# Re-pacing the background weight quantisation: new staging places for w_down chunks, finer pump points in the prologue, and the last ticks moved into the first two main-loop iterations

A Trainium2 kernel in Tile, reviewed for correctness before it was run.

## The reference

~~~python
import numpy as np
import jax
import jax.numpy as jnp
def _softmax(x, axis=-1):
    return jax.nn.softmax(x, axis=axis)
def _gelu(x):
    return jax.nn.gelu(x, approximate=True)
def _silu(x):
    return jax.nn.silu(x)
def _sigmoid(x):
    return jax.nn.sigmoid(x)
def _layernorm(x, axis=-1, eps=1e-05):
    m = jnp.mean(x, axis=axis, keepdims=True)
    v = jnp.var(x, axis=axis, keepdims=True)
    return (x - m) / jnp.sqrt(v + eps)
def _scatter_add(tgt, idx, src, axis=0):
    return tgt.at[idx].add(src)
def _segment_sum(src, seg, n):
    return jax.ops.segment_sum(src, seg, n)
kernel_name = 'mk_xattn_ffn_d1_seqx_r2_9b4629'
def setup_inputs(seed: int=0):
    np.random.seed(seed)
    _w = jnp.asarray
    def _rec_inputs():
        import jax
        import jax.numpy as jnp
        _rk = jax.random.key(seed)
        x = -0.000125 + 0.9999 * jax.random.normal(jax.random.fold_in(_rk, 1), (8, 1024, 512), jnp.float32)
        _lenS = 1024 - jax.random.randint(jax.random.fold_in(_rk, 7), (8,), 0, max(1, 1024 // 4) + 1, jnp.int32)
        _lenS2 = 64 - jax.random.randint(jax.random.fold_in(_rk, 8), (8,), 0, max(1, 64 // 4) + 1, jnp.int32)
        _ctx_768P = jax.random.normal(jax.random.fold_in(_rk, 11), (8, 16, 384), jnp.float32)
        _ctx_768c = jax.random.dirichlet(jax.random.fold_in(_rk, 511), 0.3 * jnp.ones((16,), jnp.float32), (8, 64))
        _ctx_768t = jnp.einsum('bsk,bkd->bsd', _ctx_768c, _ctx_768P)
        _ctx_768t = _ctx_768t * jax.lax.rsqrt(jnp.mean(jnp.square(_ctx_768t)) + 1e-12) * 0.953939
        ctx_768 = 0.00272024 + 0.999456 * (_ctx_768t + 0.3 * jax.random.normal(jax.random.fold_in(_rk, 611), (8, 64, 384), jnp.float32))
        return (x, ctx_768)
    x, ctx_768 = _rec_inputs()
    def _L0_xattn_setup():
        import jax, jax.numpy as jnp
        import numpy as np
        QUERY_DIM = 512
        CONTEXT_DIM = 384
        HEADS = 8
        DIM_HEAD = 64
        INNER = HEADS * DIM_HEAD
        key = jax.random.key(seed)
        ks = jax.random.split(key, 7)
        B, S, L = (8, 2048, 77)
        x = jax.random.normal(ks[0], (B, S, QUERY_DIM), dtype=jnp.float32)
        context = jax.random.normal(ks[1], (B, L, CONTEXT_DIM), dtype=jnp.float32)
        Wq = jax.random.normal(ks[2], (QUERY_DIM, INNER), dtype=jnp.float32) * QUERY_DIM ** (-0.5)
        Wk = jax.random.normal(ks[3], (CONTEXT_DIM, INNER), dtype=jnp.float32) * CONTEXT_DIM ** (-0.5)
        Wv = jax.random.normal(ks[4], (CONTEXT_DIM, INNER), dtype=jnp.float32) * CONTEXT_DIM ** (-0.5)
        Wo = jax.random.normal(ks[5], (INNER, QUERY_DIM), dtype=jnp.float32) * INNER ** (-0.5)
        bo = jax.random.normal(ks[6], (QUERY_DIM,), dtype=jnp.float32) * 0.01
        return {'x': x, 'context': context, 'Wq': Wq, 'Wk': Wk, 'Wv': Wv, 'Wo': Wo, 'bo': bo}
    _L0_xattn_all = _L0_xattn_setup()
    _L0_xattn_in = {k: v for k, v in _L0_xattn_all.items() if k in ('Wq', 'Wk', 'Wv', 'Wo', 'bo')}
    del _L0_xattn_all
    def _L0_ffn_setup():
        import jax, jax.numpy as jnp
        import numpy as np
        HIDDEN = 512
        INNER = 2048
        def _weight_quant(w):
            scale = 1.0 / jnp.clip(jnp.mean(jnp.abs(w)), 1e-05)
            wq = jnp.clip(jnp.round(w * scale), -1.0, 1.0) / scale
            return w + jax.lax.stop_gradient(wq - w)
        def _act_quant(x):
            scale = 127.0 / jnp.clip(jnp.max(jnp.abs(x), axis=-1, keepdims=True), 1e-05)
            xq = jnp.clip(jnp.round(x * scale), -128.0, 127.0) / scale
            return x + jax.lax.stop_gradient(xq - x)
        def _bitlinear(x, w):
            return jnp.einsum('bsi,oi->bso', _act_quant(x), _weight_quant(w))
        key = jax.random.key(seed)
        k0, k1, k2, k3 = jax.random.split(key, 4)
        x = jax.random.normal(k0, (4, 1024, HIDDEN), dtype=jnp.float32)
        w_gate = jax.random.normal(k1, (INNER, HIDDEN), dtype=jnp.float32) / np.sqrt(HIDDEN)
        w_up = jax.random.normal(k2, (INNER, HIDDEN), dtype=jnp.float32) / np.sqrt(HIDDEN)
        w_down = jax.random.normal(k3, (HIDDEN, INNER), dtype=jnp.float32) / np.sqrt(INNER)
        return {'x': x, 'w_gate': w_gate, 'w_up': w_up, 'w_down': w_down}
    _L0_ffn_all = _L0_ffn_setup()
    _L0_ffn_in = {k: v for k, v in _L0_ffn_all.items() if k in ('w_gate', 'w_up', 'w_down')}
    del _L0_ffn_all
    return {'x': x, 'ctx_768': ctx_768, 'L0_xattn_Wq': _L0_xattn_in['Wq'], 'L0_xattn_Wk': _L0_xattn_in['Wk'], 'L0_xattn_Wv': _L0_xattn_in['Wv'], 'L0_xattn_Wo': _L0_xattn_in['Wo'], 'L0_xattn_bo': _L0_xattn_in['bo'], 'L0_ffn_w_gate': _L0_ffn_in['w_gate'], 'L0_ffn_w_up': _L0_ffn_in['w_up'], 'L0_ffn_w_down': _L0_ffn_in['w_down']}
def reference(x, ctx_768, L0_xattn_Wq, L0_xattn_Wk, L0_xattn_Wv, L0_xattn_Wo, L0_xattn_bo, L0_ffn_w_gate, L0_ffn_w_up, L0_ffn_w_down):
    import jax
    import jax.numpy as jnp
    def _L0_xattn_ref(x, context, Wq, Wk, Wv, Wo, bo):
        import jax, jax.numpy as jnp
        import numpy as np
        QUERY_DIM = 512
        CONTEXT_DIM = 384
        HEADS = 8
        DIM_HEAD = 64
        INNER = HEADS * DIM_HEAD
        B, S, _ = x.shape
        L = context.shape[1]
        scale = DIM_HEAD ** (-0.5)
        q = (x @ Wq).reshape(B, S, HEADS, DIM_HEAD).transpose(0, 2, 1, 3)
        k = (context @ Wk).reshape(B, L, HEADS, DIM_HEAD).transpose(0, 2, 1, 3)
        v = (context @ Wv).reshape(B, L, HEADS, DIM_HEAD).transpose(0, 2, 1, 3)
        attn = jnp.einsum('bhsd,bhld->bhsl', q, k) * scale
        attn = jax.nn.softmax(attn, axis=-1)
        out = jnp.einsum('bhsl,bhld->bhsd', attn, v)
        out = out.transpose(0, 2, 1, 3).reshape(B, S, INNER)
        return out @ Wo + bo
    def _L0_ffn_ref(x, w_gate, w_up, w_down):
        import jax, jax.numpy as jnp
        import numpy as np
        HIDDEN = 512
        INNER = 2048
        def _weight_quant(w):
            scale = 1.0 / jnp.clip(jnp.mean(jnp.abs(w)), 1e-05)
            wq = jnp.clip(jnp.round(w * scale), -1.0, 1.0) / scale
            return w + jax.lax.stop_gradient(wq - w)
        def _act_quant(x):
            scale = 127.0 / jnp.clip(jnp.max(jnp.abs(x), axis=-1, keepdims=True), 1e-05)
            xq = jnp.clip(jnp.round(x * scale), -128.0, 127.0) / scale
            return x + jax.lax.stop_gradient(xq - x)
        def _bitlinear(x, w):
            return jnp.einsum('bsi,oi->bso', _act_quant(x), _weight_quant(w))
        gate = jax.nn.silu(_bitlinear(x, w_gate))
        up = _bitlinear(x, w_up)
        return _bitlinear(gate * up, w_down)
    x = x + _L0_xattn_ref(_layernorm(x, axis=-1), ctx_768, L0_xattn_Wq, L0_xattn_Wk, L0_xattn_Wv, L0_xattn_Wo, L0_xattn_bo)
    x = x + _L0_ffn_ref(_layernorm(x, axis=-1), L0_ffn_w_gate, L0_ffn_w_up, L0_ffn_w_down)
    return x
_drawn_inputs = setup_inputs
def setup_inputs(seed=0):
    import zlib
    import numpy as np
    out = dict(_drawn_inputs(seed))
    spreads = {}
    factors = {'L0_xattn_bo': 5.807}
    for name, (base, spread) in spreads.items():
        noise = np.random.default_rng([zlib.crc32(name.encode()), seed]).standard_normal(out[name].shape)
        drawn = base * np.exp(spread * noise) if base else spread * noise
        out[name] = jnp.asarray(drawn.astype(out[name].dtype))
    for name, factor in factors.items():
        out[name] = (out[name] * factor).astype(out[name].dtype)
    return out
~~~

## The kernel before

This version passed the check below.

~~~python
from contextlib import ExitStack
import concourse.bass as bass
import concourse.tile as tile
from concourse import mybir
from concourse.bass import ts
from concourse.masks import make_identity
from concourse._compat import with_exitstack
F32 = mybir.dt.float32
BF16 = mybir.dt.bfloat16
U16 = mybir.dt.uint16
AF = mybir.ActivationFunctionType
ALU = mybir.AluOpType
AX = mybir.AxisListType
PSUM = bass.MemoryType.PSUM
ET = mybir.EngineType
ALL = {ET.PE, ET.Activation, ET.DVE, ET.Pool, ET.SP}
P = 128
HEADS = 8
EPS = 1e-5
CLIP = 1e-5
MAGIC = 12582912.0
@with_exitstack
def xattn_ffn_kernel(
    ctx: ExitStack,
    tc: tile.TileContext,
    x: bass.AP,
    context: bass.AP,
    w_q: bass.AP,
    w_k: bass.AP,
    w_v: bass.AP,
    w_o: bass.AP,
    b_o: bass.AP,
    w_gate: bass.AP,
    w_up: bass.AP,
    w_down: bass.AP,
    out: bass.AP,
):
    nc = tc.nc
    B, S, D = x.shape
    L, C = context.shape[1:]
    FF = w_gate.shape[0]
    ND = D // P
    NC = C // P
    NF = FF // P
    NS = FF // 512
    BL = B * L
    NT = S // P
    NQ = NT // 2
    NU = B * NT
    LEAD = 6
    HALF = FF // 2
    assert D == 512 and L * 2 == P and D == HEADS * 64 and BL == 512
    const = ctx.enter_context(tc.tile_pool(name="const", bufs=1))
    apool = ctx.enter_context(tc.tile_pool(name="apool", bufs=1))
    small = ctx.enter_context(tc.tile_pool(name="small", bufs=4))
    fpool = ctx.enter_context(tc.tile_pool(name="fpool", bufs=2))
    ps_m = ctx.enter_context(tc.tile_pool(name="ps_m", bufs=2, space=PSUM))
    ps_g = ctx.enter_context(tc.tile_pool(name="ps_g", bufs=6, space=PSUM))
    ctx.enter_context(tc.manual_schedule(engines=ALL))
    def product(name):
        return ps_m.tile([P, 512], F32, tag="mm", name=name)
    def bank(name):
        return ps_g.tile([P, 512], F32, tag="gu", name=name)
    def transposed(name):
        return bank(name).rearrange("p (n m) -> p n m", n=ND)
    ident = const.tile([P, P], F32, name="ident")
    make_identity(nc, ident)
    ones = const.tile([P, P], F32, name="ones")
    nc.vector.memset(ones, 1.0)
    magic = const.tile([P, 1], F32, name="magic")
    nc.vector.memset(magic, MAGIC)
    neg_half = const.tile([P, 1], F32, name="neg_half")
    nc.gpsimd.memset(neg_half, -0.5)
    wq_t = const.tile([P, ND, D], F32, name="wq_t")
    wo_sb = const.tile([P, ND, D], F32, name="wo_sb")
    bo_sb = const.tile([P, D], F32, name="bo_sb")
    k_t = const.tile([P, ND, BL], F32, name="k_t")
    v_t = const.tile([P, ND, BL], F32, name="v_t")
    wg_t = const.tile([P, NF, ND, P], BF16, name="wg_t")
    arena = const.tile([P, 2 * ND * FF], BF16, name="arena")
    wu_t = arena[:, : ND * FF].rearrange("p (n c f) -> p n c f", n=NF, c=ND)
    wd_t = arena[:, ND * FF :].rearrange("p (f d) -> p f d", f=NF)
    score_rooms = [const.tile([P, ND, 512], F32, name=f"score_w_{i}") for i in range(3)]
    value_rooms = [const.tile([P, ND, D], F32, name=f"value_w_{i}") for i in range(3)]
    x_room = const.tile([P, 10 * D], F32, name="x_room")
    ln_room = const.tile([P, 4 * D], F32, name="ln_room")
    room = const.tile([P, 6 * D * 2], F32, name="room")
    h_rooms = [room[:, ts(i, 2 * D)] for i in range(3)]
    hq_rooms = [room[:, 6 * D + i * D :][:, :D].bitcast(BF16) for i in range(2)]
    hq_t_rooms = [
        room[:, 8 * D + 2 * i * D :][:, : 2 * D].bitcast(BF16).rearrange("p (f t) -> p f t", f=NF)
        for i in range(2)
    ]
    w_step = const.tile([P, 3], F32, name="w_step")
    w_scale = const.tile([P, 3], F32, name="w_scale")
    x_in = x.rearrange("b (p q r) d -> b q p r d", p=P, q=NQ)
    x_out = out.rearrange("b (p q r) d -> b q p r d", p=P, q=NQ)
    x_tiles = {}
    def load_x(pair):
        t = x_room[:, ts(pair % 5, 2 * D)].rearrange("p (r d) -> p r d", r=2)
        nc.sync.dma_start(out=t, in_=x_in[pair // NQ, pair % NQ])
        x_tiles[pair] = t
    def x_tile(i):
        return x_tiles[i // 2][:, i % 2, :]
    at = 0
    def early(*shape):
        nonlocal at
        n = 2 * shape[0] * shape[1]
        t = arena[:, at : at + n].bitcast(F32).rearrange("p (n d) -> p n d", n=shape[0])
        at += n
        return t
    wk_sb = early(NC, D)
    wv_sb = early(NC, D)
    ctx_t = early(NC, BL)
    ctx_sb = early(BL // P, C)
    wq_sb = early(ND, D)
    nc.sync.dma_start(
        out=ctx_sb,
        in_=context.rearrange("b l c -> (b l) c").rearrange("(n p) c -> p n c", p=P),
    )
    nc.sync.dma_start(out=wk_sb, in_=w_k.rearrange("(n p) d -> p n d", p=P))
    nc.sync.dma_start(out=wq_sb, in_=w_q.rearrange("(n p) d -> p n d", p=P))
    load_x(0)
    nc.sync.dma_start(out=wv_sb, in_=w_v.rearrange("(n p) d -> p n d", p=P))
    def transpose_context(c):
        pt = transposed(f"ctx_tp_{c}")
        for n in range(BL // P):
            nc.tensor.transpose(pt[:, n, :], ctx_sb[:, n, ts(c, P)], ident)
        nc.vector.tensor_copy(ctx_t[:, c, :], pt.rearrange("p n m -> p (n m)"))
    early_cols, late_cols = slice(0, 2 * L), slice(2 * L, BL)
    def project_context(w_sb, to, name, j, cols):
        pm = bank(f"{name}_{j}")[:, : cols.stop - cols.start]
        for c in range(NC):
            nc.tensor.matmul(
                pm, lhsT=w_sb[:, c, ts(j, P)], rhs=ctx_t[:, c, cols],
                start=(c == 0), stop=(c == NC - 1),
            )
        nc.scalar.copy(to[:, j, cols], pm)
    def transpose_wq(j):
        pt = transposed(f"wq_tp_{j}")
        for n in range(ND):
            nc.tensor.transpose(pt[:, n, :], wq_sb[:, n, ts(j, P)], ident)
        row = pt.rearrange("p n m -> p (n m)")
        st = small.tile([P, 6], F32, tag="st", name=f"st_wq_{j}")
        nc.vector.bn_stats(st, row)
        mv = small.tile([P, 2], F32, tag="mv", name=f"mv_wq_{j}")
        nc.vector.bn_aggr(mv, st)
        nc.vector.tensor_scalar(wq_t[:, j, :], row, mv[:, 0:1], None, ALU.subtract)
    score_w, value_w = {}, {}
    def make_score_w(two, c, evacuate=nc.vector.tensor_copy):
        if c == 0:
            for b in (2 * two, 2 * two + 1):
                score_w[b] = score_rooms[b % 3]
        pm = [bank(f"score_ps_{two}_{c}_{h}") for h in range(2)]
        for j in range(ND):
            for h in range(2):
                rows = slice(64 * h, 64 * h + 64)
                nc.tensor.matmul(
                    pm[h][:, ts(j, P)], lhsT=wq_t[rows, j, ts(c, P)],
                    rhs=k_t[rows, j, ts(two, 2 * L)], start=True, stop=True,
                )
        for h in range(2):
            frm = pm[h].rearrange("p (j b l) -> p b j l", j=ND, b=2)
            for b in range(2):
                to = score_w[2 * two + b][:, c, :].rearrange("p (j h l) -> p h j l", j=ND, h=2)
                evacuate(to[:, h], frm[:, b])
    def make_value_w(two, j, evacuate=nc.vector.tensor_copy):
        if j == 0:
            for b in (2 * two, 2 * two + 1):
                value_w[b] = value_rooms[b % 3]
        pm = [bank(f"value_ps_{two}_{j}_{h}") for h in range(2)]
        for h in range(2):
            rows = slice(64 * h, 64 * h + 64)
            nc.tensor.matmul(
                pm[h], lhsT=v_t[rows, j, ts(two, 2 * L)], rhs=wo_sb[rows, j, :],
                start=True, stop=True,
            )
        for h in range(2):
            for b in range(2):
                to = value_w[2 * two + b][64 * h : 64 * h + 64, j, :]
                frm = pm[h][64 * b : 64 * b + 64, :]
                if j == 0 and h == 0:
                    nc.vector.tensor_tensor(to, frm, bo_sb[64 * b : 64 * b + 64, :], ALU.add)
                else:
                    (nc.scalar.copy, evacuate)[h](to, frm)
    def norm_stats(src, name, gain):
        st = small.tile([P, 6], F32, tag="st", name=f"st_{name}")
        nc.vector.bn_stats(st, src)
        mv = small.tile([P, 2], F32, tag="mv", name=f"mv_{name}")
        nc.vector.bn_aggr(mv, st)
        ve = small.tile([P, 1], F32, tag="ve", name=f"ve_{name}")
        nc.gpsimd.tensor_scalar(ve, mv[:, 1:2], EPS, gain, ALU.add, ALU.mult)
        rs = small.tile([P, 1], F32, tag="rs", name=f"rs_{name}")
        nc.gpsimd.tensor_tensor(rs, ve, neg_half, ALU.pow)
        return mv, rs
    def act_scale(am, steps, name):
        step = small.tile([P, 1], F32, tag="step", name=f"step_{name}")
        nc.vector.tensor_scalar(step, am, CLIP, 1.0 / 127.0, ALU.max, ALU.mult)
        scale = small.tile([P, 1], F32, tag="scale", name=f"scale_{name}")
        nc.vector.reciprocal(scale, step)
        dq = small.tile([P, 2], F32, tag="dq", name=f"dq_{name}")
        n = steps.shape[1]
        nc.vector.tensor_scalar(dq[:, :n], steps, step, None, ALU.mult)
        return scale, dq
    def split(src, name):
        halves = apool.tile([P, 2, D], U16, tag=f"{name[0]}2", name=f"split_{name}")
        nc.gpsimd.tensor_copy(halves, src.bitcast(U16).rearrange("p (d h) -> p h d", h=2))
        halves_t = apool.tile([P, 2 * ND, P], U16, tag=f"{name[0]}2_t", name=f"split_t_{name}")
        nc.sync.dma_start_transpose(out=halves_t, in_=halves.rearrange("p h d -> p (h d)"))
        return halves_t
    def join(copy, halves_t, name):
        whole = apool.tile([P, ND, P], F32, tag=f"{name[0]}_t", name=f"{name[0]}_t_{name}")
        copy(
            whole.rearrange("p c t -> p (c t)").bitcast(U16).rearrange("p (m h) -> p h m", h=2),
            halves_t.rearrange("p (h c) t -> p h (c t)", h=2),
        )
        return whole
    class Attention:
        def __init__(self, i):
            self.i, self.b, self.name = i, i // NT, f"a{i}"
        def transpose_x(self):
            self.x = x_tile(self.i)
            pt = transposed(f"x_tp_{self.name}")
            for c in range(ND):
                nc.tensor.transpose(pt[:, c, :], self.x[:, ts(c, P)], ident)
            self.x_t = apool.tile([P, ND, P], F32, tag="x_t", name=f"x_t_{self.name}")
            nc.scalar.copy(self.x_t, pt)
        def split_x(self):
            self.x = x_tile(self.i)
            self.x2_t = split(self.x, f"x_{self.name}")
        def join_x(self):
            self.x_t = join(nc.scalar.copy, self.x2_t, f"x_{self.name}")
        def split_p(self):
            self.p2_t = split(self.p.rearrange("p h l -> p (h l)"), f"p_{self.name}")
        def join_p(self):
            self.p_t = join(nc.gpsimd.tensor_copy, self.p2_t, f"p_{self.name}")
        def stats(self):
            _, self.rs = norm_stats(x_tile(self.i), self.name, 64.0)
        def scores(self, chunks):
            if chunks[0] == 0:
                self.pm = product(f"scores_{self.name}")
            for c in chunks:
                nc.tensor.matmul(
                    self.pm, lhsT=self.x_t[:, c, :], rhs=score_w[self.b][:, c, :],
                    start=(c == 0), stop=(c == ND - 1),
                )
        def softmax(self, between=None):
            pm = self.pm.rearrange("p (h l) -> p h l", h=HEADS)
            mx = small.tile([P, HEADS], F32, tag="mx", name=f"mx_{self.name}")
            nc.vector.tensor_reduce(mx, pm, AX.X, ALU.max)
            self.p = apool.tile([P, HEADS, L], F32, tag="p", name=f"p_{self.name}", bufs=2)
            p = self.p
            nc.vector.tensor_tensor(
                p, pm, mx.unsqueeze(2).to_broadcast([P, HEADS, L]), ALU.subtract
            )
            nc.scalar.activation(p, p, AF.Exp, scale=self.rs)
            if between:
                between()
            sm = small.tile([P, HEADS], F32, tag="sm", name=f"sm_{self.name}")
            nc.vector.tensor_reduce(sm, p, AX.X, ALU.add)
            rc = small.tile([P, HEADS], F32, tag="rc", name=f"rc_{self.name}")
            nc.vector.reciprocal(rc, sm)
            nc.gpsimd.tensor_tensor(
                p, p, rc.unsqueeze(2).to_broadcast([P, HEADS, L]), ALU.mult
            )
        def transpose_p(self):
            pt = transposed(f"p_tp_{self.name}")
            p = self.p.rearrange("p h l -> p (h l)")
            for j in range(ND):
                nc.tensor.transpose(pt[:, j, :], p[:, ts(j, P)], ident)
            self.p_t = apool.tile([P, ND, P], F32, tag="p_t", name=f"p_t_{self.name}")
            nc.scalar.copy(self.p_t, pt)
        def output(self, chunks):
            if chunks[0] == 0:
                self.pm = product(f"attn_{self.name}")
            for j in chunks:
                nc.tensor.matmul(
                    self.pm, lhsT=self.p_t[:, j, :], rhs=value_w[self.b][:, j, :],
                    start=(j == 0), stop=(j == ND - 1),
                )
        def residual(self):
            nc.vector.tensor_tensor(self.x, self.pm, self.x, ALU.add)
    class FeedForward:
        def __init__(self, i):
            self.i, self.name = i, f"f{i}"
        def stats(self):
            self.x = x_tile(self.i)
            self.mv, self.rs = norm_stats(self.x, self.name, 1.0)
        def normalise(self):
            self.ln = ln_room[:, ts(self.i % 2, D)]
            nc.vector.tensor_scalar(
                self.ln, self.x, self.mv[:, 0:1], self.rs, ALU.subtract, ALU.mult
            )
        def scale_x(self):
            am = small.tile([P, 1], F32, tag="am", name=f"am_x_{self.name}")
            nc.vector.tensor_reduce(am, self.ln, AX.X, ALU.max, apply_absolute_value=True)
            self.scale, self.dq = act_scale(am, w_step[:, 0:2], f"x_{self.name}")
        def quantise_x(self):
            ln = self.ln
            nc.scalar.activation(ln, ln, AF.Identity, bias=magic, scale=self.scale)
            xq = fpool.tile([P, D], BF16, tag="xq", name=f"xq_{self.name}")
            nc.gpsimd.tensor_scalar(xq, ln, -MAGIC, 1.0, ALU.add, ALU.mult)
            self.xq_t = fpool.tile([P, ND, P], BF16, tag="xq_t", name=f"xq_t_{self.name}")
            nc.sync.dma_start_transpose(out=self.xq_t, in_=xq)
        def gate_up(self, s):
            if s == 0:
                self.h, self.ps = [], {}
                self.am = small.tile([P, 2], F32, tag="am_h", name=f"am_h_{self.name}")
            if s % 2 == 0:
                self.h.append(h_rooms[(2 * self.i + s // 2) % 3])
            pg = bank(f"g_{self.name}_{s}")
            pu = bank(f"u_{self.name}_{s}")
            for ps, w_t in ((pg, wg_t), (pu, wu_t)):
                for c in range(ND):
                    nc.tensor.matmul(
                        ps, lhsT=self.xq_t[:, c, :], rhs=w_t[:, ts(s, 4), c, :],
                        start=(c == 0), stop=(c == ND - 1),
                    )
            self.ps[s] = pg, pu
        def intermediate(self, s):
            pg, pu = self.ps[s]
            h = self.h[s // 2]
            sg = ln_room[:, 2 * D + s % 2 * D :][:, :D]
            nc.scalar.activation(sg, pg, AF.Silu, scale=self.dq[:, 0:1])
            nc.vector.scalar_tensor_tensor(
                h[:, ts(s % 2, 512)], pu, self.dq[:, 1:2], sg, ALU.mult, ALU.mult
            )
            if s % 2 == 1:
                nc.vector.tensor_reduce(
                    self.am[:, s // 2 : s // 2 + 1], h, AX.X, ALU.max, apply_absolute_value=True
                )
        def scale_h(self):
            am = small.tile([P, 1], F32, tag="am", name=f"am_{self.name}")
            nc.vector.tensor_reduce(am, self.am, AX.X, ALU.max)
            self.scale, self.dq = act_scale(am, w_step[:, 2:3], f"h_{self.name}")
        def quantise_h(self):
            self.hq_t = hq_t_rooms[self.i % 2]
            for i in range(2):
                h = self.h[i]
                nc.scalar.activation(h, h, AF.Identity, bias=magic, scale=self.scale)
                hq = hq_rooms[i]
                nc.gpsimd.tensor_scalar(hq, h, -MAGIC, 1.0, ALU.add, ALU.mult)
                nc.sync.dma_start_transpose(out=self.hq_t[:, ts(i, NF // 2), :], in_=hq)
        def output(self):
            pm = product(f"down_{self.name}")
            for f in range(NF):
                nc.tensor.matmul(
                    pm, lhsT=self.hq_t[:, f, :], rhs=wd_t[:, f, :],
                    start=(f == 0), stop=(f == NF - 1),
                )
            nc.vector.scalar_tensor_tensor(
                self.x, pm, self.dq[:, 0:1], self.x, ALU.mult, ALU.add
            )
            if self.i % 2 == 1:
                pair = self.i // 2
                nc.sync.dma_start(out=x_out[pair // NQ, pair % NQ], in_=x_tiles[pair])
    weights = [(w_gate, wg_t), (w_up, wu_t), (w_down, wd_t)]
    chunks = {}
    spare = [room[:, ts(i, 2048)] for i in range(3)]
    spare += [t.rearrange("p c d -> p (c d)") for t in (score_rooms[2], value_rooms[2], wq_sb)]
    spare += [x_room[:, 6 * D :], ln_room]
    places = {0: (0, 1, 2, 3), 1: (4, 5, 6, 7), 2: (0, 1, 2, 3)}
    def load_chunk(i, c):
        w = weights[i][0]
        t = spare[places[i][c]]
        if i < 2:
            nc.sync.dma_start(
                out=t.rearrange("p (n d) -> p n d", d=D),
                in_=w[ts(c, 4 * P), :].rearrange("(n p) d -> p n d", p=P),
            )
        else:
            nc.sync.dma_start(out=t, in_=w[ts(c, P), :])
        chunks[i, c] = t
    sums = [small.tile([P, 4], F32, tag=f"wsum_{i}", name=f"wsum_{i}", bufs=1) for i in range(3)]
    unused = arena[:, 6 * NC * D :][:, :2048]
    def chunk_sum(i, c, eng):
        t, to = chunks[i, c], sums[i][:, c : c + 1]
        if eng == "A":
            nc.scalar.activation(unused, t, AF.Abs, accum_out=to)
        else:
            nc.vector.tensor_reduce(to, t, AX.X, ALU.add, apply_absolute_value=True)
    def weight_scale(i):
        total = small.tile([P, 1], F32, tag="wtot", name=f"wtot_{i}")
        nc.vector.tensor_reduce(total, sums[i], AX.X, ALU.add)
        pm = product(f"wtot_ps_{i}")
        nc.tensor.matmul(pm[:, 0:1], lhsT=ones, rhs=total, start=True, stop=True)
        nc.vector.tensor_scalar(
            w_step[:, i : i + 1], pm[:, 0:1], 1.0 / (FF * D), CLIP, ALU.mult, ALU.max
        )
        nc.vector.reciprocal(w_scale[:, i : i + 1], w_step[:, i : i + 1])
    def round_half(n):
        i, c, g = n // 8, n % 8 // 2, n % 2
        part, scale = chunks[i, c][:, ts(g, 1024)], w_scale[:, i : i + 1]
        if g == 1:
            nc.scalar.activation(part, part, AF.Identity, bias=magic, scale=scale)
        else:
            nc.vector.tensor_scalar(part, part, scale, MAGIC, ALU.mult, ALU.add)
    def clip_half(n):
        part = chunks[n // 8, n % 8 // 2][:, ts(n % 2, 1024)]
        nc.vector.tensor_scalar(part, part, MAGIC - 1.0, MAGIC + 1.0, ALU.max, ALU.min)
    def transpose_half(n):
        i, c, g = n // 8, n % 8 // 2, n % 2
        part, w_t = chunks[i, c][:, ts(g, 1024)], weights[i][1]
        tag = ("x2", "p2", "x2_t", "p2_t")[n % 4]
        wq = apool.tile([P, 2 * D], BF16, tag=tag, name=f"wq_{n}")
        nc.gpsimd.tensor_scalar(wq, part, -MAGIC, 1.0, ALU.add, ALU.mult)
        if i < 2:
            to = w_t[:, 4 * c + 2 * g :][:, :2].rearrange("p n c f -> p (n c) f")
        else:
            to = w_t[:, ts(g, 8), ts(c, P)]
        nc.sync.dma_start_transpose(out=to, in_=wq)
    def tick(i, t):
        if t < 8:
            round_half(8 * i + t)
        if 0 < t < 9:
            clip_half(8 * i + t - 1)
        if t > 1:
            transpose_half(8 * i + t - 2)
    att = [Attention(i) for i in range(NU)]
    ffn = [FeedForward(i) for i in range(NU)]
    both = list(range(ND // 2)), list(range(ND // 2, ND))
    every = list(range(ND))
    loads = {(0, 3): (2, 0), (0, 5): (2, 1), (0, 7): (2, 2), (0, 9): (2, 3)}
    chunk_sums = {
        (0, 1): (1, 0), (0, 2): (1, 1), (0, 3): (1, 2), (0, 4): (1, 3), (1, 1): (2, 0),
        (1, 3): (2, 1), (1, 5): (2, 2), (1, 7): (2, 3),
    }
    background = []
    for i in range(3):
        for t in range(10):
            background.append((tick, i, t))
            if (i, t) in loads:
                background.append((load_chunk, *loads[i, t]))
            if (i, t) == (1, 7):
                background.append((load_x, 3))
            if (i, t) in chunk_sums:
                background.append((chunk_sum, *chunk_sums[i, t], "AD"[chunk_sums[i, t][1] % 2]))
            if t == 7 and i < 2:
                background.append((weight_scale, i + 1))
    def pump(n):
        while n > 0 and background:
            f, *args = background.pop(0)
            f(*args)
            n -= f not in (load_chunk, load_x)
    for c in range(4):
        load_chunk(0, c)
    nc.sync.dma_start(out=wo_sb, in_=w_o.rearrange("(n p) d -> p n d", p=P))
    nc.sync.dma_start(out=bo_sb, in_=b_o.unsqueeze(0).partition_broadcast(P).rearrange("p o d -> p (o d)"))
    load_x(1)
    load_chunk(1, 0)
    for c in range(NC):
        transpose_context(c)
    for j in range(ND):
        project_context(wk_sb, k_t, "k", j, early_cols)
    transpose_wq(0)
    transpose_wq(1)
    project_context(wk_sb, k_t, "k_late", 0, late_cols)
    transpose_wq(2)
    project_context(wk_sb, k_t, "k_late", 1, late_cols)
    transpose_wq(3)
    load_chunk(1, 1)
    load_chunk(1, 2)
    load_chunk(1, 3)
    load_x(2)
    chunk_sum(0, 0, "A")
    project_context(wk_sb, k_t, "k_late", 2, late_cols)
    att[0].transpose_x()
    att[0].stats()
    project_context(wk_sb, k_t, "k_late", 3, late_cols)
    chunk_sum(0, 1, "A")
    for c in range(ND):
        make_score_w(0, c)
    chunk_sum(0, 2, "A")
    chunk_sum(0, 3, "A")
    for j in range(ND):
        project_context(wv_sb, v_t, "v", j, early_cols)
    weight_scale(0)
    att[0].scores(every)
    att[0].softmax()
    att[1].transpose_x()
    att[1].stats()
    project_context(wv_sb, v_t, "v_late", 0, late_cols)
    pump(4)
    project_context(wv_sb, v_t, "v_late", 1, late_cols)
    pump(3)
    att[1].scores(every)
    pump(4)
    att[1].softmax()
    att[2].transpose_x()
    att[2].stats()
    for j in range(ND):
        make_value_w(0, j)
        pump(1)
        if j < 2:
            project_context(wv_sb, v_t, "v_late", j + 2, late_cols)
    for i in range(2, LEAD):
        att[i - 2].transpose_p()
        att[i].scores(every)
        pump(3)
        att[i].softmax()
        att[i - 2].output(every)
        att[i - 2].residual()
        pump(1)
        att[i + 1].transpose_x()
        att[i + 1].stats()
        pump(2)
    att[LEAD - 2].transpose_p()
    ffn[0].stats()
    ffn[0].normalise()
    ffn[0].scale_x()
    ffn[0].quantise_x()
    pump(100)
    loaded = LEAD // 2 + 1
    for k in range(NU + 1):
        f = ffn[k] if k < NU else None
        down = ffn[k - 1] if k > 0 else None
        quant = ffn[k + 1] if k + 1 < NU else None
        a = att[k + LEAD] if k + LEAD < NU else None
        prev = att[k + LEAD - 1] if k + LEAD - 1 < NU else None
        after = att[k + LEAD + 1] if k + LEAD + 1 < NU else None
        if k % 2 == 1 and loaded < NU // 2:
            load_x(loaded)
            loaded += 1
        if down:
            down.quantise_h()
        if a:
            nc.scalar.preload_act_table(AF.Exp)
        if quant:
            quant.stats()
        if a:
            a.scores(every)
        def between():
            nc.scalar.preload_act_table(AF.Silu)
            if quant:
                quant.normalise()
        if k == 0:
            att[LEAD - 2].output(every)
            att[LEAD - 2].residual()
            prev.transpose_p()
        if a:
            a.softmax(between)
            a.split_p()
        elif quant:
            quant.normalise()
        if quant:
            quant.scale_x()
        if prev:
            prev.output(both[0])
        if f:
            f.gate_up(0)
            f.intermediate(0)
        if quant:
            quant.quantise_x()
        if prev:
            prev.output(both[1])
            prev.residual()
        if f:
            f.gate_up(1)
            f.intermediate(1)
        if after:
            after.stats()
            after.split_x()
        for s in range(2, NS):
            if f:
                f.gate_up(s)
                f.intermediate(s)
        if a:
            a.join_p()
        if after:
            after.join_x()
        if f:
            f.scale_h()
        if a:
            two, at = divmod(a.i, 2 * NT)
            if two + 1 < B // 2:
                if 8 <= at < 12:
                    make_score_w(two + 1, at - 8, nc.scalar.copy)
                elif 12 <= at:
                    make_value_w(two + 1, at - 12, nc.scalar.copy)
        if down:
            down.output()
_INS = [
    "x", "ctx_768", "L0_xattn_Wq", "L0_xattn_Wk", "L0_xattn_Wv", "L0_xattn_Wo", "L0_xattn_bo",
    "L0_ffn_w_gate", "L0_ffn_w_up", "L0_ffn_w_down",
]
_OUTS = [((8, 1024, 512), "float32")]
def kernel(**inputs):
    import numpy as _np
    import concourse.bacc as _bacc
    import concourse.tile as _tile
    from concourse import mybir as _mybir
    from concourse.bass_utils import run_bass_kernel_spmd as _run
    nc = _bacc.Bacc("TRN2", target_bir_lowering=False, num_devices=1)
    arrays, args = {}, []
    for name in _INS:
        a = _np.ascontiguousarray(inputs[name])
        arrays[f"in_{name}_dram"] = a
        args.append(nc.dram_tensor(f"in_{name}_dram", a.shape, _mybir.dt.from_np(a.dtype), kind="ExternalInput").ap())
    for i, (shape, dtype) in enumerate(_OUTS):
        dt = _mybir.dt.from_np(_np.dtype(dtype))
        args.append(nc.dram_tensor(f"out_{i}_dram", shape, dt, kind="ExternalOutput").ap())
    with _tile.TileContext(nc) as tc:
        xattn_ffn_kernel(tc, *args)
    r = _run(nc, [arrays], core_ids=[0])
    got = tuple(r.results[0][f"out_{i}_dram"] for i in range(len(_OUTS)))
    return got[0]
~~~

## The change

The change spreads the background quantisation of `w_gate`, `w_up` and `w_down` more evenly, so that it fills gaps in the attention prologue without delaying it. Chunks of `w_down` are staged in rooms 0, 1, 3 and 4, which leaves the `hq_t` room free. Up to nine background entries are carried into `k < 2` of the main loop, because `w_down` is first needed by `down.output()` at the end of `k = 1`. Sums, loads and pump points are moved to match.

~~~diff
--- before.py
+++ after.py
@@ -358,9 +358,9 @@
     chunks = {}
     spare = [room[:, ts(i, 2048)] for i in range(3)]
     spare += [t.rearrange("p c d -> p (c d)") for t in (score_rooms[2], value_rooms[2], wq_sb)]
     spare += [x_room[:, 6 * D :], ln_room]
-    places = {0: (0, 1, 2, 3), 1: (4, 5, 6, 7), 2: (0, 1, 2, 3)}
+    places = {0: (0, 1, 2, 3), 1: (4, 5, 6, 7), 2: (0, 1, 3, 4)}
     def load_chunk(i, c):
         w = weights[i][0]
         t = spare[places[i][c]]
         if i < 2:
@@ -419,11 +419,11 @@
     att = [Attention(i) for i in range(NU)]
     ffn = [FeedForward(i) for i in range(NU)]
     both = list(range(ND // 2)), list(range(ND // 2, ND))
     every = list(range(ND))
-    loads = {(0, 3): (2, 0), (0, 5): (2, 1), (0, 7): (2, 2), (0, 9): (2, 3)}
+    loads = {(0, 3): (2, 0), (0, 5): (2, 1), (0, 9): (2, 2), (1, 3): (2, 3)}
     chunk_sums = {
-        (0, 1): (1, 0), (0, 2): (1, 1), (0, 3): (1, 2), (0, 4): (1, 3), (1, 1): (2, 0),
+        (0, 0): (1, 0), (0, 2): (1, 1), (0, 4): (1, 2), (0, 6): (1, 3), (1, 1): (2, 0),
         (1, 3): (2, 1), (1, 5): (2, 2), (1, 7): (2, 3),
     }
     background = []
     for i in range(3):
@@ -475,42 +475,45 @@
     for j in range(ND):
         project_context(wv_sb, v_t, "v", j, early_cols)
     weight_scale(0)
     att[0].scores(every)
-    att[0].softmax()
+    pump(2)
+    att[0].softmax(lambda: pump(1))
+    pump(1)
+    project_context(wv_sb, v_t, "v_late", 0, late_cols)
     att[1].transpose_x()
     att[1].stats()
-    project_context(wv_sb, v_t, "v_late", 0, late_cols)
-    pump(4)
+    pump(2)
     project_context(wv_sb, v_t, "v_late", 1, late_cols)
-    pump(3)
+    pump(1)
     att[1].scores(every)
-    pump(4)
-    att[1].softmax()
+    pump(2)
+    att[1].softmax(lambda: pump(1))
+    pump(1)
     att[2].transpose_x()
     att[2].stats()
     for j in range(ND):
         make_value_w(0, j)
-        pump(1)
         if j < 2:
             project_context(wv_sb, v_t, "v_late", j + 2, late_cols)
+        pump(1)
     for i in range(2, LEAD):
         att[i - 2].transpose_p()
         att[i].scores(every)
-        pump(3)
-        att[i].softmax()
+        pump(2)
+        att[i].softmax(lambda: pump(1))
         att[i - 2].output(every)
         att[i - 2].residual()
-        pump(1)
         att[i + 1].transpose_x()
         att[i + 1].stats()
-        pump(2)
+        pump(1)
     att[LEAD - 2].transpose_p()
     ffn[0].stats()
     ffn[0].normalise()
     ffn[0].scale_x()
     ffn[0].quantise_x()
-    pump(100)
+    while len(background) > 9:
+        pump(1)
     loaded = LEAD // 2 + 1
     for k in range(NU + 1):
         f = ffn[k] if k < NU else None
         down = ffn[k - 1] if k > 0 else None
@@ -550,21 +553,27 @@
             f.gate_up(0)
             f.intermediate(0)
         if quant:
             quant.quantise_x()
+        if k < 2:
+            pump(2)
         if prev:
             prev.output(both[1])
             prev.residual()
         if f:
             f.gate_up(1)
             f.intermediate(1)
+        if k < 2:
+            pump(2)
         if after:
             after.stats()
             after.split_x()
         for s in range(2, NS):
             if f:
                 f.gate_up(s)
                 f.intermediate(s)
+            if k < 2:
+                pump(1)
         if a:
             a.join_p()
         if after:
             after.join_x()
~~~

## The check

The check is the build for the chip, then a run in the instruction-level simulator with its race detector on. The run must end, and the outputs must be finite and agree with the reference within bounds. The ways it can end:

A. it passes
B. a data race: two accesses to the same memory (SBUF, PSUM or DRAM) that nothing orders, a PSUM bank conflict among them
C. a semaphore race: a wait that different increments can meet, or an increment or clear that is not ordered with a wait and can change what the wait sees
D. deadlock or hang: instructions wait on each other for ever, whether the build finds the cycle, the simulator stops, or the run times out
E. NaN or inf turns up in an output or on the way
F. wrong values: finite, but they differ from the reference by more than the check allows
G. a read of memory that was never written or still holds another tile's data, or an access out of bounds
H. the build refuses the kernel: no space, an operand or instruction that the hardware rules do not allow, or a check of the builder such as low-precision accumulation
I. the chip stops the program with an error

## The review, before the run

**Where the background list stands.** It holds 30 ticks, 8 sums and 2 weight scales, so 40 counted entries, plus 5 loads. The prologue pumps 15 up to the end of the `make_value_w` loop and 4 in each of four attention trips, so 31. Entry 31 is `tick(2, 0)`. The loop `while len(background) > 9` therefore does nothing, and `tick(2, 1)` to `tick(2, 9)` run inside the main loop. At k = 0 the pumps run ticks 1–2, 3–4, 5 and 6. At k = 1 they run 7–8 and 9.

**Least trusted: the shared `apool` tags.** `transpose_half` takes `tag = ("x2", "p2", "x2_t", "p2_t")[n % 4]` from a pool with `bufs=1`. The attention `split` and `join` use the same tags. Previously every tick ended before the first `split_p`; now they interleave.
- At k = 0, `a.split_p()` for tile 6 fills `p2_t`. Its reader is `a.join_p()`, after the `s` loop.
- Ticks 2, 3 and 4 transpose n = 16, 17 and 18, with tags `x2`, `p2` and `x2_t`. The first and third are free, and `p2` is released once its transposing DMA has read it.
- Tick 5, pumped after `f.intermediate(2)`, runs `transpose_half(19)`. Since 19 % 4 = 3, it wants `p2_t`.
- The first write of `wq_19` is `nc.gpsimd.tensor_scalar(wq, part, ...)`. It needs the slot of tile 6's `p2_t`, which is released only after `join_p`.
- `join_p` is `join(nc.gpsimd.tensor_copy, ...)`, later on the same engine. `tc.manual_schedule(engines=ALL)` keeps the written order, and the Trainium skill's PSUM page describes the GpSimd queue as strict FIFO.

The Pool write waits for a release that needs a Pool instruction behind it. The slot can never be freed. The same cycle returns at k = 1: tick 9 transposes n = 23, also `p2_t`, between `att[7].split_p()` and its `join_p()`.

**Second fault: `room`.** Chunk (2,0) sits in `spare[0]`, which is `room[:, 0:2048]`, the same bytes as `h_rooms[0]` and `h_rooms[1]`. Before k = 0 only half 16 has been rounded. `f.intermediate(0)` then writes silu·up into `room[:, 0:512]`. Only afterwards does `pump(2)` clip and transpose half 16.
- Small h values clip to `MAGIC - 1`, so 512 columns of this chunk of `w_down` become −1.
- `am_h` for `ffn[0]` becomes about 1.26e7.

Tracked dependencies would order these accesses as written, so this would be finite wrong output, not a race. It matters only if the build gets through.

**Checked and safe.**
- `load_chunk(2,0)`, `(2,1)`, `(2,2)` and `(2,3)` follow ticks (0,5 or earlier), and each follows the last transpose of the chunk it replaces: n = 1, 3, 7 and 9.
- `load_x(3)` runs in the last pump of i = 4, before `att[6].transpose_x()` in i = 5. It follows n = 12, the last use of those bytes by chunk (1,2).
- `ffn[0].normalise()` writes `ln_room` after entry 30, which transposes n = 15.
- `wu_t` is first written at entry 19, in the i = 2 trip. The last `v_late` projection from `wv_sb` and `ctx_t` comes earlier.
- The scratch `unused` overlaps `wd_t`, but the last scalar-engine sum is entry 24 and the first `wd_t` write is tick (2,2).
- `weight_scale(2)` is entry 28, before `tick(2, 0)`. With `att[5].pm` live it takes the second `mm` bank and is evacuated at once.
- `score_rooms[2]` is rewritten at k = 2 and `value_rooms[2]` at k = 6, after both chunks are consumed.
- The nine ticks would finish before `down.output()` at k = 1.
- `hq_rooms` is first written at k = 1, after n = 18 and 19 are transposed in written order.
- Tile shapes are unchanged: each shared tag is 2048 bytes per partition in both uses.

Chances: A 2%, B 2%, C 1%, D 79%, E 1%, F 11%, G 2%, H 1%, I 1%.

Forecast: D.

## The result

The version deadlocked.

~~~text
DeadlockException: Deadlock detected!
Tile wq_19_873 (needed by I-874, InstTensorScalarPtr from kernel.py::406) is waiting for a slot of tag 'p2_t' of pool 'apool' (bufs=1); all of that tag's slots are held by split_t_p_a6_783.
If the tiles on a line above must be live at the same time, raise bufs= for their tag or give some of them another tag.
  line 611, in kernel: with _tile.TileContext(nc) as tc:
~~~

## Why

**The fault.** The change carries background work into the main loop. That work takes slots from tags which attention tiles in the same loop also use, and one of them, `p2_t`, is held for most of a trip. Four lines meet:

- `tag = ("x2", "p2", "x2_t", "p2_t")[n % 4]` in `transpose_half`, an unchanged line;
- `apool = ctx.enter_context(tc.tile_pool(name="apool", bufs=1))`, so `p2_t` has one slot;
- `while len(background) > 9:`, which replaces `pump(100)`;
- the new `if k < 2:` pumps, in particular the `pump(1)` inside `for s in range(2, NS):`.

**The count.** The list holds 30 ticks, 8 chunk sums and 2 weight scales, so 40 counted entries. The prologue pumps 15 up to the end of the `make_value_w` loop and 4 in each of the trips i = 2 to 5, so 31. Entry 31 is `tick(2, 0)`. Exactly nine entries remain, `tick(2, 1)` to `tick(2, 9)`, and the `while` loop pumps none of them.

**Code order at k = 0.**
1. `a.split_p()` runs for `att[6]`. It passes the name `p_a6`, so `split` writes `split_t_p_a6` into the slot of `p2_t`.
2. The two `pump(2)` calls run ticks 1 to 4. They transpose halves 16, 17 and 18 under tags `x2`, `p2` and `x2_t`.
3. After `f.intermediate(2)`, `pump(1)` runs `tick(2, 5)`, which calls `transpose_half(19)`. Since 19 % 4 = 3, `wq_19` wants `p2_t`. Its first write is `nc.gpsimd.tensor_scalar(wq, part, ...)`.
4. After the `s` loop, `a.join_p()` reads `split_t_p_a6` with `nc.gpsimd.tensor_copy`. This is its last reader.

The holder is therefore written first, the waiter comes next, and the holder's last read comes after the waiter. Both of the latter are GpSimd instructions, which `tc.manual_schedule(engines=ALL)` keeps in written order. The write of `wq_19` waits for a release that depends on an instruction behind it on its own engine. The message names this pair: `wq_19_873` waits for `p2_t`, held by `split_t_p_a6_783`.

In the earlier version `pump(100)` emptied the list before the first `split_p`, so no weight tile met an attention tile in these tags.

**Repair (not run).** One small repair is to put `pump(100)` back in place of the `while` loop. All nine ticks then come before any `split_p`, the cycle is gone and the new in-loop pumps find an empty list. This removes the ordering itself and does not merely silence the check, but it gives up the overlap.

To keep the overlap, halves 16 to 23 could use only `x2` and `p2`, for example `("x2", "p2")[n % 2]`. Each earlier tile in those two tags is last read by a transposing DMA that stands before the next writer in the code.

That alone would expose a second fault, found by reading. Chunk (2, 0) lies in `room[:, 0:2048]`. Half 16 has only been rounded when `f.intermediate(0)` writes `h_rooms[0]`, and it is clipped and transposed afterwards. Two more ticks would have to run before the loop, that is `> 7` in place of `> 9`. Restoring `pump(100)` removes this fault too.

The new `places`, `loads` and `chunk_sums` entries and the prologue lambdas do not form this cycle themselves. The three tables keep the count at 40, and the lambdas run before the first `split_p`.

**Not settled.** The message prints the waiter and the holder, but not the missing release; that it is `join_p` comes from the code. The same pattern at k = 1, where `tick(2, 9)` wants `p2_t` for half 23 between `split_p` and `join_p` of `att[7]`, was not reported. The effect of the `room` overlap was never run.

## On a chip

The build stops, so nothing reaches a chip. If the wait were emitted it would hang there too, since the Trainium skill's page "PSUM — Partial Sum Buffer" calls the GpSimd queue strict FIFO and the release stands behind the waiter. Without the wait, `wq_19` would overwrite `split_t_p_a6` before `join_p` reads it and spoil the attention weights of tile 6; this rests on the code.

## The review in hindsight

The review was right, down to the tile, the tag and the holder. The deciding step was to count the background entries to 31 before the main loop and then map each remaining half through `n % 4`. That put half 19 on `p2_t` between `a.split_p()` and `a.join_p()`. Noting that `join_p` runs on GpSimd, the engine of the waiting write, turned a late release into a cycle. It also kept the overlap in `room` apart as a fault that would show only if the build got through, which fits a build that stopped.

One line among the safe points is worded wrongly. It says that the four loads of `w_down` "follow ticks (0,5 or earlier)". The `loads` table puts chunk (2, 2) after tick (0, 9) and chunk (2, 3) after tick (1, 3). The half numbers that follow in the same line, 1, 3, 7 and 9, are right, so the conclusion stands.

## What to carry to other kernels

When deferred work moves into a loop, list every tag it borrows and check whether that loop holds a tile of the tag at the new point. With `bufs=1`, find the holder's last reader: if it comes later in the code and on the engine of the new tile's first writer, a fixed schedule cannot free the slot. Count the deferred entries exactly, because a tag chosen by an index modulo four makes only some of them collide. Do the same for rooms shared by hand, where no slot check guards the reuse.
